# A change to a kernel

A Trainium2 kernel in Tile for eight cores. Each change is traced through the code before it is run; then its result is given, and at the end why.

## The inputs

From the reference program:

~~~python
kernel_name = 'mk_xattn_seq_d1_seqx_r8_48d724'
~~~

The reference program's inputs, by name, type and shape, before any split over the cores:

~~~text
x: bfloat16 [8, 256, 128]
ctx_768: bfloat16 [8, 1601, 96]
L0_xattn_wq1: bfloat16 [128, 1024]
L0_xattn_wk1: bfloat16 [128, 1024]
L0_xattn_wv1: bfloat16 [128, 1024]
L0_xattn_wo1: bfloat16 [1024, 128]
L0_xattn_bo1: bfloat16 [128]
L0_xattn_g1: bfloat16 [128]
L0_xattn_b1: bfloat16 [128]
L0_xattn_wq2: bfloat16 [128, 1024]
L0_xattn_wk2: bfloat16 [96, 1024]
L0_xattn_wv2: bfloat16 [96, 1024]
L0_xattn_wo2: bfloat16 [1024, 128]
L0_xattn_bo2: bfloat16 [128]
L0_xattn_g2: bfloat16 [128]
L0_xattn_b2: bfloat16 [128]
L0_xattn_w_ff1: bfloat16 [128, 1024]
L0_xattn_b_ff1: bfloat16 [1024]
L0_xattn_w_ff2: bfloat16 [512, 128]
L0_xattn_b_ff2: bfloat16 [128]
L0_xattn_g3: bfloat16 [128]
L0_xattn_b3: bfloat16 [128]
~~~

## The kernel

This version passes the check below. Lines that stand in the diff are not repeated here, as marked.

~~~python
# ... lines 1 to 8 stand in the diff
def kernel(tc, ins, outs):
    nc = tc.nc
    out = outs[0]
    W = {k[len("L0_xattn_"):]: v for k, v in ins.items() if k.startswith("L0_xattn_")}
    x_d = ins["x"][0, :, :]
    c_d = ins["ctx_768"][0, :, :]
# ... lines 15 to 322 stand in the diff
~~~

## The check

Each version is built for the chip and then run in the instruction-level simulator with its race detector on. The run must end, and the outputs must be finite and agree with the reference within bounds. A version can fail by a data race, a semaphore race, a deadlock, NaN or inf, wrong values, a read of memory that it has not written, or a refusal by the build. The simulator fills memory that was never written with NaN and refuses most reads of bytes that still belong to an earlier tile. Tile gives a tile its slot at its first write; tiles of one tag take their slots in the order in which the code first writes them, while other ready work may be reordered; a deadlock over slots is found when the kernel is built.

## Change 1, to the kernel above

~~~diff
--- before.py
+++ after.py
@@ -1,8 +1,10 @@
 from concourse import bass, mybir
 BF = mybir.dt.bfloat16
 F32 = mybir.dt.float32
+I32 = mybir.dt.int32
 ACTF = mybir.ActivationFunctionType
 OP = mybir.AluOpType
+AX = mybir.AxisListType
 ALL = ("core_a", "core_b", "hbm")
 def input_shard_spec():
     return {"x": (ALL, None, None), "ctx_768": (ALL, None, None)}
@@ -15,308 +17,452 @@
     with (
         tc.sbuf_pool(name="const", bufs=1) as cp,
         tc.sbuf_pool(name="work", bufs=3) as wp,
-        tc.psum_pool(name="big", bufs=2) as bigp,
-        tc.psum_pool(name="acc", bufs=2) as accp,
+        tc.psum_pool(name="am", bufs=1) as amp,
     ):
-        x_sb = cp.tile([128, 2, 128], BF, name="x_sb")
-        vt = cp.tile([128, 128], BF, name="vt")
-        ident = cp.tile([128, 128], BF, name="ident")
-        wq1 = cp.tile([128, 1024], BF, name="wq1")
-        wk1 = cp.tile([128, 1024], BF, name="wk1")
-        wv1 = cp.tile([128, 1024], BF, name="wv1")
-        wq2 = cp.tile([128, 1024], BF, name="wq2")
-        wk2 = cp.tile([96, 1024], BF, name="wk2")
-        wv2 = cp.tile([96, 1024], BF, name="wv2")
-        wo1 = cp.tile([128, 8, 128], BF, name="wo1")
-        wo2 = cp.tile([128, 8, 128], BF, name="wo2")
-        wf1 = cp.tile([128, 1024], BF, name="wf1")
-        wf2 = cp.tile([128, 4, 128], BF, name="wf2")
-        cst = cp.tile([128, 12, 96], BF, name="cst")
-        ctl = cp.tile([65, 96], BF, name="ctl")
-        nc.sync.dma_start(out=x_sb[:], in_=x_d.rearrange("(t p) d -> p t d", p=128))
-        nc.gpsimd.memset(vt[:], 0.0)
-        nc.gpsimd.memset(ident[:], 0.0)
-        nc.gpsimd.affine_select(out=ident[:], in_=ident[:], compare_op=OP.not_equal, fill=1.0,
-                                base=0, pattern=[[-1, 128]], channel_multiplier=1)
-        nc.scalar.dma_start(out=wq1[:], in_=W["wq1"][:, :])
+        def ct(shape, dt, name):
+            return cp.tile(shape, dt, name=name)
+        x_sb = ct([128, 2, 128], BF, "x_sb")
+        vt = ct([128, 128], BF, "vt")
+        ident = ct([128, 128], BF, "ident")
+        zw = ct([128, 512], BF, "zw")
+        wq1 = ct([128, 1024], BF, "wq1")
+        wk1 = ct([128, 1024], BF, "wk1")
+        wv1 = ct([128, 1024], BF, "wv1")
+        wq2 = ct([128, 1024], BF, "wq2")
+        wk2 = ct([96, 1024], BF, "wk2")
+        wv2 = ct([96, 1024], BF, "wv2")
+        wo1 = ct([128, 8, 128], BF, "wo1")
+        wo2 = ct([128, 8, 128], BF, "wo2")
+        wf1 = ct([128, 1024], BF, "wf1")
+        wf2 = ct([128, 4, 128], BF, "wf2")
+        cst = ct([128, 12, 96], BF, "cst")
+        ctl = ct([65, 96], BF, "ctl")
+        neg_half = ct([128, 2], F32, "neg_half")
+        ones = ct([128, 1], F32, "ones")
+        vcol = ct([128, 17], F32, "vcol")
+        rall = ct([128, 2, 2, 16], F32, "rall")
+        hT = ct([128, 256], BF, "hT")
+        qT1 = ct([128, 8, 256], BF, "qT1")
+        kT1 = ct([128, 8, 256], BF, "kT1")
+        v1 = ct([128, 2, 16, 65], BF, "v1")
+        condT = ct([96, 1601], BF, "condT")
+        ctz = ct([96, 2, 128], BF, "ctz")
+        wqT = ct([128, 8, 128], BF, "wqT")
+        wkT = ct([128, 8, 96], BF, "wkT")
+        A = ct([128, 16, 96], BF, "A")
+        V2 = ct([128, 12, 16, 65], BF, "V2")
+        V2t = ct([128, 16, 65], BF, "V2t")
+        Vl = ct([128, 16, 65], BF, "Vl")
+        x1 = ct([128, 2, 128], F32, "x1")
+        x2 = ct([128, 2, 128], F32, "x2")
+        h2T = ct([128, 2, 128], BF, "h2T")
+        h3T = ct([128, 2, 128], BF, "h3T")
+        QT = ct([96, 2, 16, 128], BF, "QT")
+        et = ct([128, 2, 8, 128], BF, "et")
+        el = ct([128, 2, 16], BF, "el")
+        oT = ct([128, 2, 8, 128], BF, "oT")
+        y = ct([128, 2, 128], BF, "y")
+        every = ct([128, 8, 256], BF, "every")
+        V2tv = V2t[:].rearrange("p (a b) c -> p a b c", b=2)
+        Av = A[:].rearrange("p (a b) c -> p a b c", b=2)
+        wv2p = wv2[:].rearrange("k (a b d) -> k a b d", b=2, d=64)
+        nc.sync.dma_start(out=x_sb[:], in_=x_d.rearrange("(p t) d -> p t d", t=2))
+        nc.sync.dma_start(out=cst[:], in_=c_d[0:1536, :].rearrange("(p c) d -> p c d", c=12))
+        nc.sync.dma_start(out=wv2[:], in_=W["wv2"][:, :])
+        nc.sync.dma_start(out=wq1[:], in_=W["wq1"][:, :])
         nc.sync.dma_start(out=wk1[:], in_=W["wk1"][:, :])
-        for i, n in enumerate(["g1", "b1", "g2", "b2", "g3", "b3"]):
-            nc.sync.dma_start(out=vt[i:i + 1, :], in_=W[n][:].unsqueeze(0))
-        nc.sync.dma_start(out=vt[6:14, :], in_=W["b_ff1"][:].rearrange("(a b) -> a b", b=128))
-        for i, n in enumerate(["bo1", "bo2", "b_ff2"]):
-            nc.sync.dma_start(out=vt[14 + i:15 + i, :], in_=W[n][:].unsqueeze(0))
-        nc.sync.dma_start(out=cst[:], in_=c_d[0:1536, :].rearrange("(p c) d -> p c d", c=12))
+        nc.sync.dma_start(out=wv1[:], in_=W["wv1"][:, :])
+        nc.sync.dma_start(out=wq2[:], in_=W["wq2"][:, :])
+        nc.sync.dma_start(out=wk2[:], in_=W["wk2"][:, :])
         nc.sync.dma_start(out=ctl[:], in_=c_d[1536:1601, :])
-        nc.scalar.dma_start(out=wv1[:], in_=W["wv1"][:, :])
-        nc.scalar.dma_start(out=wq2[:], in_=W["wq2"][:, :])
-        nc.sync.dma_start(out=wk2[:], in_=W["wk2"][:, :])
-        nc.sync.dma_start(out=wv2[:], in_=W["wv2"][:, :])
         nc.sync.dma_start(out=wo1[:], in_=W["wo1"][:, :].rearrange("(c p) d -> p c d", p=128))
         nc.sync.dma_start(out=wo2[:], in_=W["wo2"][:, :].rearrange("(c p) d -> p c d", p=128))
         nc.sync.dma_start(out=wf1[:], in_=W["w_ff1"][:, :])
         nc.sync.dma_start(out=wf2[:], in_=W["w_ff2"][:, :].rearrange("(c p) d -> p c d", p=128))
-        half_t = cp.tile([128, 2], F32, name="half_t")
-        nc.gpsimd.memset(half_t[:], -0.5)
-        vcol = cp.tile([128, 17], F32, name="vcol")
-        rall = cp.tile([128, 2, 2, 16], F32, name="rall")
+        nc.vector.memset(zw[:], 0.0)
+        nc.vector.memset(vt[:], 0.0)
+        nc.gpsimd.memset(ident[:], 0.0)
+        nc.gpsimd.affine_select(out=ident[:], in_=ident[:], compare_op=OP.not_equal, fill=1.0,
+                                base=0, pattern=[[-1, 128]], channel_multiplier=1)
+        for i, n in enumerate(["g1", "b1", "g2", "b2", "g3", "b3"]):
+            nc.gpsimd.dma_start(out=vt[i:i + 1, :], in_=W[n][:].unsqueeze(0))
+        nc.gpsimd.memset(neg_half[:], -0.5)
+        nc.gpsimd.dma_start(out=vt[6:14, :], in_=W["b_ff1"][:].rearrange("(a b) -> a b", b=128))
+        for i, n in enumerate(["bo1", "bo2", "b_ff2"]):
+            nc.gpsimd.dma_start(out=vt[14 + i:15 + i, :], in_=W[n][:].unsqueeze(0))
+        nc.vector.memset(ones[:], 1.0)
+        nc.vector.memset(v1[:, :, :, 64:65], 1.0)
+        nc.vector.memset(ctz[:], 0.0)
+        nc.vector.memset(V2[:, :, :, 64:65], 1.0)
+        nc.vector.memset(V2t[:, :, 64:65], 0.0)
+        nc.vector.memset(V2tv[0:64, :, 0, 64:65], 1.0)
+        nc.vector.memset(V2tv[64:128, :, 1, 64:65], 1.0)
+        nc.vector.memset(Vl[:, :, 64:65], 1.0)
         def sel(r):
             return ident[:, r:r + 1].to_broadcast([128, 128])
-        def acc_tile(name):
-            return accp.tile([128, 512], F32, name=name, tag="acc")
+        def acc_tile(name, shape=(128, 512), dt=F32):
+            return amp.tile(list(shape), dt, name=name, tag="acc")
+        def misc_tile(name, shape=(128, 512), dt=F32):
+            return amp.tile(list(shape), dt, name=name, tag="misc")
+        pools = {}
+        def m2_tile(name, shape=(128, 512), dt=F32):
+            return pools["m2"].tile(list(shape), dt, name=name, tag="m2")
+        def s1_tile(name, shape=(128, 2, 512), dt=F32):
+            return pools["s1"].tile(list(shape), dt, name=name, tag="s1")
         def big_tile(name):
-            return bigp.tile([128, 3, 512], F32, name=name, tag="big")
+            return pools["big"].tile([128, 3, 512], F32, name=name, tag="big")
+        def ccopy(eng, o, i):
+            if eng == "a":
+                nc.scalar.copy(o, i)
+            else:
+                nc.vector.tensor_copy(o, i)
         def ln_stats(src, mv):
             st = wp.tile([128, 6], F32, name="bnst")
             nc.vector.bn_stats(out=st[:], in_=src)
             nc.vector.bn_aggr(out=mv, in_=st[:])
-        def ln_rstd(mv, rs, n):
+        def ln_rstd(var, rs, n):
             ve = wp.tile([128, 2], F32, name="ve")
-            nc.gpsimd.tensor_scalar(out=ve[:, 0:n], in0=mv, scalar1=1e-5, scalar2=None, op0=OP.add)
-            nc.gpsimd.tensor_tensor(out=rs, in0=ve[:, 0:n], in1=half_t[:, 0:n], op=OP.pow)
-        def ln_norm_T(src, mean, rs, gi, hT_out):
+            nc.vector.tensor_scalar(out=ve[:, 0:n], in0=var, scalar1=1e-5, scalar2=None, op0=OP.add)
+            nc.gpsimd.tensor_tensor(out=rs, in0=ve[:, 0:n], in1=neg_half[:, 0:n], op=OP.pow)
+        def ln_norm(src, mean, rs):
             nrm = wp.tile([128, 128], BF, name="nrm")
             nc.vector.tensor_scalar(out=nrm[:], in0=src, scalar1=mean, scalar2=rs, op0=OP.subtract, op1=OP.mult)
-            pt = accp.tile([128, 128], BF, name="pt", tag="acc")
+            return nrm
+        def ln_T(nrm, gi, hT_out, ptile):
+            pt = ptile("pt", (128, 128), BF)
             nc.tensor.transpose(pt[:], nrm[:], ident[:])
             nc.vector.tensor_scalar(out=hT_out, in0=pt[:], scalar1=vcol[:, gi:gi + 1], scalar2=vcol[:, gi + 1:gi + 2],
                                     op0=OP.mult, op1=OP.add)
-        pv = accp.tile([128, 128], BF, name="pv", tag="acc")
-        nc.tensor.transpose(pv[:], vt[:], ident[:])
-        nc.vector.tensor_copy(vcol[:], pv[:, 0:17])
-        hT = cp.tile([128, 256], BF, name="hT")
-        mv1 = cp.tile([128, 2, 2], F32, name="mv1")
-        rs1 = cp.tile([128, 2], F32, name="rs1")
-        for t in range(2):
-            ln_stats(x_sb[:, t, :], mv1[:, t, :])
-        ln_rstd(mv1[:, :, 1], rs1[:], 2)
-        for t in range(2):
-            ln_norm_T(x_sb[:, t, :], mv1[:, t, 0:1], rs1[:, t:t + 1], 0, hT[:, t * 128:(t + 1) * 128])
-        qT1 = cp.tile([128, 8, 256], BF, name="qT1")
-        kT1 = cp.tile([128, 8, 256], BF, name="kT1")
-        v1 = cp.tile([128, 2, 16, 65], BF, name="v1")
-        nc.gpsimd.memset(v1[:, :, :, 64:65], 1.0)
-        for pp in range(4):
-            pq = big_tile("pq")
-            for i in range(2):
-                p = 2 * pp + i
-                nc.tensor.matmul(pq[:, 0, i * 256:(i + 1) * 256], lhsT=wq1[:, p * 128:(p + 1) * 128], rhs=hT[:], start=True, stop=True)
-                nc.tensor.matmul(pq[:, 1, i * 256:(i + 1) * 256], lhsT=wk1[:, p * 128:(p + 1) * 128], rhs=hT[:], start=True, stop=True)
-            nc.scalar.copy(qT1[:, 2 * pp:2 * pp + 2, :].rearrange("p a b -> p (a b)"), pq[:, 0, :])
-            nc.vector.tensor_copy(kT1[:, 2 * pp:2 * pp + 2, :].rearrange("p a b -> p (a b)"), pq[:, 1, :])
-        for c in range(2):
-            pb = big_tile("pvv")
-            for j in range(2):
-                nc.tensor.matmul(pb[:, j, :], lhsT=hT[:, c * 128:(c + 1) * 128], rhs=wv1[:, j * 512:(j + 1) * 512], start=True, stop=True)
-            nc.vector.tensor_copy(v1[:, c, :, 0:64], pb[:, 0:2, :].rearrange("p a (h d) -> p (a h) d", d=64))
-        condT = cp.tile([96, 1601], BF, name="condT")
-        ctz = cp.tile([96, 2, 128], BF, name="ctz")
-        nc.gpsimd.memset(ctz[:], 0.0)
-        for c0, n in ((0, 6), (6, 6)):
-            pc = bigp.tile([96, 2, 1024], BF, name="pc", tag="big")
-            for i in range(n):
-                nc.tensor.transpose(pc[:, 0, i * 128:(i + 1) * 128], cst[:, c0 + i, :], ident[:])
-            nc.vector.tensor_copy(condT[:, c0 * 128:(c0 + n) * 128], pc[:, 0, 0:n * 128])
-        pc2 = accp.tile([96, 128], BF, name="pc2", tag="acc")
-        nc.tensor.transpose(pc2[:, 0:65], ctl[:], ident[0:65, 0:65])
-        nc.vector.tensor_copy(condT[:, 1536:1601], pc2[:, 0:65])
-        nc.gpsimd.tensor_copy(ctz[:, 0, 0:64], condT[:, 1536:1600])
-        nc.gpsimd.tensor_copy(ctz[:, 1, 64:128], condT[:, 1536:1600])
-        wqT = cp.tile([128, 8, 128], BF, name="wqT")
-        wkT = cp.tile([128, 8, 96], BF, name="wkT")
-        pw = bigp.tile([128, 2, 1024], BF, name="pw", tag="big")
-        for p in range(8):
-            nc.tensor.transpose(pw[:, 0, p * 128:(p + 1) * 128], wq2[:, p * 128:(p + 1) * 128], ident[:])
-        for p in range(8):
-            nc.tensor.transpose(pw[:, 1, p * 96:(p + 1) * 96], wk2[:, p * 128:(p + 1) * 128], ident[0:96, 0:96])
-        nc.vector.tensor_copy(wqT[:].rearrange("p a b -> p (a b)"), pw[:, 0, :])
-        nc.vector.tensor_copy(wkT[:].rearrange("p a b -> p (a b)"), pw[:, 1, 0:768])
-        A = cp.tile([128, 16, 96], BF, name="A")
-        Av = A[:].rearrange("p (a b) c -> p a b c", b=2)
-        for q4 in range(2):
-            pa = big_tile("pa")
-            for i in range(4):
-                p = q4 * 4 + i
-                for par in range(2):
-                    nc.tensor.matmul(pa[:, par, i * 96:(i + 1) * 96], lhsT=wqT[par * 64:(par + 1) * 64, p, :],
-                                     rhs=wkT[par * 64:(par + 1) * 64, p, :], start=True, stop=True)
-            for par in range(2):
-                nc.vector.tensor_copy(Av[:, q4 * 4:q4 * 4 + 4, par, :], pa[:, par, 0:384].rearrange("p (a c) -> p a c", c=96))
-        V2 = cp.tile([128, 12, 16, 65], BF, name="V2")
-        V2t = cp.tile([128, 16, 65], BF, name="V2t")
-        Vl = cp.tile([128, 16, 65], BF, name="Vl")
-        nc.gpsimd.memset(V2[:, :, :, 64:65], 1.0)
-        V2tv = V2t[:].rearrange("p (a b) c -> p a b c", b=2)
-        nc.gpsimd.memset(V2t[:, :, 64:65], 0.0)
-        nc.gpsimd.memset(V2tv[0:64, :, 0, 64:65], 1.0)
-        nc.gpsimd.memset(V2tv[64:128, :, 1, 64:65], 1.0)
-        nc.gpsimd.memset(Vl[:, :, 64:65], 1.0)
-        wv2p = wv2[:].rearrange("k (a b d) -> k a b d", b=2, d=64)
-        def v2_proj(j):
-            for c0 in range(0, 12, 3):
-                pb = big_tile("pv2")
-                for i in range(3):
-                    nc.tensor.matmul(pb[:, i, :], lhsT=condT[:, (c0 + i) * 128:(c0 + i + 1) * 128],
-                                     rhs=wv2[:, j * 512:(j + 1) * 512], start=True, stop=True)
-                nc.vector.tensor_copy(V2[:, c0:c0 + 3, 8 * j:8 * j + 8, 0:64],
-                                      pb[:].rearrange("p a (h d) -> p a h d", d=64))
-        def v2_tail():
-            for par in range(2):
-                pb = acc_tile("pt2")
-                nc.tensor.matmul(pb[:], lhsT=ctz[:, par, :], rhs=wv2p[:, :, par, :], start=True, stop=True)
-                nc.vector.tensor_copy(V2tv[:, :, par, 0:64], pb[:].rearrange("p (h d) -> p h d", d=64))
-            for j in range(2):
-                pb = acc_tile("pl2")
-                nc.tensor.matmul(pb[:], lhsT=condT[:, 1600:1601].to_broadcast([96, 128]), rhs=wv2[:, j * 512:(j + 1) * 512], start=True, stop=True)
-                nc.vector.tensor_copy(Vl[:, 8 * j:8 * j + 8, 0:64], pb[:].rearrange("p (h d) -> p h d", d=64))
-        x1 = cp.tile([128, 2, 128], F32, name="x1")
-        x2 = cp.tile([128, 2, 128], F32, name="x2")
-        h2T = cp.tile([128, 2, 128], BF, name="h2T")
-        h3T = cp.tile([128, 2, 128], BF, name="h3T")
-        QT = cp.tile([96, 2, 16, 128], BF, name="QT")
-        def out_proj(on, wo, t, brow, xres):
-            oT = wp.tile([128, 8, 128], BF, name="oT")
-            po = accp.tile([128, 1024], BF, name="po", tag="acc")
-            for i in range(8):
-                nc.tensor.transpose(po[:, i * 128:(i + 1) * 128], on[:, i * 128:(i + 1) * 128], ident[:])
-            nc.vector.tensor_copy(oT[:].rearrange("p a b -> p (a b)"), po[:])
-            ps = acc_tile("ps")
-            nc.tensor.matmul(ps[:, 0:128], lhsT=sel(brow), rhs=vt[:], start=True, stop=False)
-            if xres is not None:
-                nc.tensor.matmul(ps[:, 0:128], lhsT=ident[:], rhs=xres, start=False, stop=False)
-            for i in range(8):
-                nc.tensor.matmul(ps[:, 0:128], lhsT=oT[:, i, :], rhs=wo[:, i, :], start=False, stop=(i == 7))
-            return ps
-        def self_half(t):
-            on = wp.tile([128, 1024], BF, name="on")
-            for g in range(4):
-                sc = big_tile("sc1")
-                scv = sc[:].rearrange("p b (c a q) -> p b c a q", c=2, a=2)
-                for c in range(2):
-                    for i in range(2):
-                        p = 2 * g + i
-                        for par in range(2):
-                            sl = slice(par * 64, par * 64 + 64)
-                            nc.tensor.matmul(scv[:, par, c, i, :], lhsT=kT1[sl, p, c * 128:(c + 1) * 128],
-                                             rhs=qT1[sl, p, t * 128:(t + 1) * 128], start=True, stop=True)
-                e1 = wp.tile([128, 2, 2, 2, 128], BF, name="e1")
-                nc.scalar.activation(e1[:].rearrange("p a b c d -> p (a b c d)"), sc[:, 0:2, :].rearrange("p a b -> p (a b)"), ACTF.Exp, scale=0.125)
-                ac = acc_tile("ac1")
-                first = True
-                for c in range(2):
-                    for i in range(2):
-                        for par in range(2):
-                            hh = 2 * i + par
-                            nc.tensor.matmul(ac[:, hh * 65:(hh + 1) * 65], lhsT=e1[:, par, c, i, :], rhs=v1[:, c, 4 * g + hh, :],
-                                             start=first, stop=(c == 1), skip_group_check=True)
-                            first = False
-                acv = ac[:, 0:260].rearrange("p (h d) -> p h d", d=65)
-                rr = rall[:, 0, t, 4 * g:4 * g + 4]
-                nc.vector.reciprocal(rr, acv[:, :, 64])
-                nc.vector.tensor_tensor(out=on[:, g * 256:(g + 1) * 256].rearrange("p (h d) -> p h d", d=64), in0=acv[:, :, 0:64],
-                                        in1=rr.unsqueeze(2).to_broadcast([128, 4, 64]), op=OP.mult)
-            ps = out_proj(on, wo1, t, 14, x_sb[:, t, :])
-            nc.vector.tensor_copy(x1[:, t, :], ps[:, 0:128])
+        def ln_full(src, gi, hT_out, ptile):
             mv = wp.tile([128, 2], F32, name="mv")
             rs = wp.tile([128, 1], F32, name="rs")
-            ln_stats(x1[:, t, :], mv[:])
+            ln_stats(src, mv[:])
             ln_rstd(mv[:, 1:2], rs[:], 1)
-            ln_norm_T(x1[:, t, :], mv[:, 0:1], rs[:], 2, h2T[:, t, :])
-            for g in range(4):
-                pq = acc_tile("pq2")
+            nrm = ln_norm(src, mv[:, 0:1], rs[:])
+            ln_T(nrm, gi, hT_out, ptile)
+        def cond_T(c0, n, eng, ptile):
+            pc = ptile("pc", (96, 1024), BF)
+            for i in range(n):
+                nc.tensor.transpose(pc[:, i * 128:(i + 1) * 128], cst[:, c0 + i, :], ident[:])
+            ccopy(eng, condT[:, c0 * 128:(c0 + n) * 128], pc[:, 0:n * 128])
+        def cond_tail(ptile):
+            pc = ptile("pc2", (96, 128), BF)
+            nc.tensor.transpose(pc[:, 0:65], ctl[:], ident[0:65, 0:65])
+            nc.vector.tensor_copy(condT[:, 1536:1601], pc[:, 0:65])
+            nc.gpsimd.tensor_copy(ctz[:, 0, 0:64], condT[:, 1536:1600])
+            nc.gpsimd.tensor_copy(ctz[:, 1, 64:128], condT[:, 1536:1600])
+        def v2_chunk(j, c, eng, ptile):
+            pb = ptile("pv2")
+            nc.tensor.matmul(pb[:], lhsT=condT[:, c * 128:(c + 1) * 128],
+                             rhs=wv2[:, j * 512:(j + 1) * 512], start=True, stop=True)
+            ccopy(eng, V2[:, c, 8 * j:8 * j + 8, 0:64], pb[:].rearrange("p (h d) -> p h d", d=64))
+        def v2_tail(par, eng, ptile):
+            pb = ptile("pt2")
+            nc.tensor.matmul(pb[:], lhsT=ctz[:, par, :], rhs=wv2p[:, :, par, :], start=True, stop=True)
+            ccopy(eng, V2tv[:, :, par, 0:64], pb[:].rearrange("p (h d) -> p h d", d=64))
+        def v2_last(j, eng, ptile):
+            pb = ptile("pl2")
+            nc.tensor.matmul(pb[:], lhsT=condT[:, 1600:1601].to_broadcast([96, 128]), rhs=wv2[:, j * 512:(j + 1) * 512], start=True, stop=True)
+            ccopy(eng, Vl[:, 8 * j:8 * j + 8, 0:64], pb[:].rearrange("p (h d) -> p h d", d=64))
+        def w2_T(which, p0, n, eng, ptile):
+            rows, src, dst = (128, wq2, wqT) if which == "q" else (96, wk2, wkT)
+            pw = ptile("pw", (128, 1024), BF)
+            for i in range(n):
+                nc.tensor.transpose(pw[:, i * rows:(i + 1) * rows], src[:, (p0 + i) * 128:(p0 + i + 1) * 128], ident[0:rows, 0:rows])
+            ccopy(eng, dst[:, p0:p0 + n, :].rearrange("p a b -> p (a b)"), pw[:, 0:n * rows])
+        def a_build(p0, eng, ptile):
+            for par in range(2):
+                pa = ptile("pa")
                 for i in range(4):
-                    nc.tensor.matmul(pq[0:96, i * 128:(i + 1) * 128], lhsT=A[:, 4 * g + i, :], rhs=h2T[:, t, :], start=True, stop=True)
-                nc.vector.tensor_copy(QT[:, t, 4 * g:4 * g + 4, :].rearrange("p a b -> p (a b)"), pq[0:96, :])
-        def cross_half(t):
-            on = wp.tile([128, 1024], BF, name="on")
-            el = wp.tile([128, 16], BF, name="el")
-            et = wp.tile([128, 8, 128], BF, name="et")
+                    nc.tensor.matmul(pa[:, i * 96:(i + 1) * 96], lhsT=wqT[par * 64:(par + 1) * 64, p0 + i, :],
+                                     rhs=wkT[par * 64:(par + 1) * 64, p0 + i, :], start=True, stop=True)
+                ccopy(eng[par], Av[:, p0:p0 + 4, par, :], pa[:, 0:384].rearrange("p (a c) -> p a c", c=96))
+        def qk_proj(g, ptq, ptk):
+            pq = ptq("pq")
+            for i in range(2):
+                nc.tensor.matmul(pq[:, i * 256:(i + 1) * 256], lhsT=wq1[:, (2 * g + i) * 128:(2 * g + i + 1) * 128], rhs=hT[:], start=True, stop=True)
+            nc.scalar.copy(qT1[:, 2 * g:2 * g + 2, :].rearrange("p a b -> p (a b)"), pq[:])
+            pk = ptk("pk")
+            for i in range(2):
+                nc.tensor.matmul(pk[:, i * 256:(i + 1) * 256], lhsT=wk1[:, (2 * g + i) * 128:(2 * g + i + 1) * 128], rhs=hT[:], start=True, stop=True)
+            nc.vector.tensor_copy(kT1[:, 2 * g:2 * g + 2, :].rearrange("p a b -> p (a b)"), pk[:])
+        def v1_proj(c, j, eng, ptile):
+            pb = ptile("pv1")
+            nc.tensor.matmul(pb[:], lhsT=hT[:, c * 128:(c + 1) * 128], rhs=wv1[:, j * 512:(j + 1) * 512], start=True, stop=True)
+            ccopy(eng, v1[:, c, 8 * j:8 * j + 8, 0:64], pb[:].rearrange("p (h d) -> p h d", d=64))
+        def self_scores(t, g, ptile, neg=None):
+            sc = ptile("sc1")
+            scv = sc[:, 0:2, :].rearrange("p b (c a q) -> p b c a q", c=2, a=2)
+            for c in range(2):
+                for i in range(2):
+                    p = 2 * g + i
+                    for par in range(2):
+                        sl = slice(par * 64, par * 64 + 64)
+                        nc.tensor.matmul(scv[:, par, c, i, :], lhsT=kT1[sl, p, c * 128:(c + 1) * 128],
+                                         rhs=qT1[sl, p, t * 128:(t + 1) * 128], start=True, stop=neg is None)
+                        if neg is not None:
+                            nc.tensor.matmul(scv[:, par, c, i, :], lhsT=neg["sel"][:, 2 * p + par:2 * p + par + 1].to_broadcast([128, 128]),
+                                             rhs=neg["mT"][:], start=False, stop=True)
+            e1 = wp.tile([128, 2, 2, 2, 128], BF, name="e1", bufs=4)
+            nc.scalar.activation(e1[:].rearrange("p a b c d -> p (a b c d)"), sc[:, 0:2, :].rearrange("p a b -> p (a b)"), ACTF.Exp, scale=0.125)
+            return e1
+        def self_pv(t, g, e1, on, ptile):
+            ac = ptile("ac1")
+            first = True
+            for c in range(2):
+                for i in range(2):
+                    for par in range(2):
+                        hh = 2 * i + par
+                        nc.tensor.matmul(ac[:, hh * 65:(hh + 1) * 65], lhsT=e1[:, par, c, i, :], rhs=v1[:, c, 4 * g + hh, :],
+                                         start=first, stop=(c == 1), skip_group_check=True)
+                        first = False
+            acv = ac[:, 0:260].rearrange("p (h d) -> p h d", d=65)
+            rr = rall[:, 0, t, 4 * g:4 * g + 4]
+            nc.vector.reciprocal(rr, acv[:, :, 64])
+            nc.vector.tensor_tensor(out=on[:, g * 256:(g + 1) * 256].rearrange("p (h d) -> p h d", d=64), in0=acv[:, :, 0:64],
+                                    in1=rr.unsqueeze(2).to_broadcast([128, 4, 64]), op=OP.mult)
+        def o_T(on, t, i0, n, eng, ptile):
+            po = ptile("po", (128, 1024), BF)
+            for i in range(n):
+                nc.tensor.transpose(po[:, i * 128:(i + 1) * 128], on[:, (i0 + i) * 128:(i0 + i + 1) * 128], ident[:])
+            ccopy(eng, oT[:, t, i0:i0 + n, :].rearrange("p a b -> p (a b)"), po[:, 0:n * 128])
+        def o_proj(ps, wo, t, i0, n, brow=None, xres=None):
+            if brow is not None:
+                nc.tensor.matmul(ps, lhsT=sel(brow), rhs=vt[:], start=True, stop=False)
+            if xres is not None:
+                nc.tensor.matmul(ps, lhsT=ident[:], rhs=xres, start=False, stop=False)
+            for i in range(i0, i0 + n):
+                nc.tensor.matmul(ps, lhsT=oT[:, t, i, :], rhs=wo[:, i, :], start=False, stop=(i == 7))
+        def q2_proj(t, g, eng, ptile):
+            pq = ptile("pq2")
+            for i in range(4):
+                nc.tensor.matmul(pq[0:96, i * 128:(i + 1) * 128], lhsT=A[:, 4 * g + i, :], rhs=h2T[:, t, :], start=True, stop=True)
+            ccopy(eng, QT[:, t, 4 * g:4 * g + 4, :].rearrange("p a b -> p (a b)"), pq[0:96, :])
+        def last_scores(t, g2, ptile, neg=None):
+            pl = ptile("pl")
+            for i in range(8):
+                h = 8 * g2 + i
+                nc.tensor.matmul(pl[:, i:i + 1], lhsT=QT[:, t, h, :], rhs=condT[:, 1600:1601], start=True, stop=True)
+            src = pl[:, 0:8]
+            if neg is not None:
+                ls = wp.tile([128, 8], F32, name="ls")
+                nc.vector.tensor_tensor(out=ls[:], in0=src, in1=neg["nm"][:, 8 * g2:8 * g2 + 8], op=OP.add)
+                src = ls[:]
+            nc.scalar.activation(el[:, t, 8 * g2:8 * g2 + 8], src, ACTF.Exp, scale=0.125)
+        def tail_scores(t, g2, ptile, neg=None):
             QTv = QT[:, t].rearrange("k (a b) q -> k a b q", b=2)
-            def tails():
-                pl = acc_tile("pl")
-                for h in range(16):
-                    nc.tensor.matmul(pl[:, h:h + 1], lhsT=QT[:, t, h, :], rhs=condT[:, 1600:1601], start=True, stop=True)
-                nc.scalar.activation(el[:], pl[:, 0:16], ACTF.Exp, scale=0.125)
-                sc = big_tile("sct")
-                for j in range(2):
-                    for par in range(2):
-                        nc.tensor.matmul(sc[:, j, :], lhsT=ctz[:, par, :], rhs=QTv[:, 4 * j:4 * j + 4, par, :],
-                                         start=(par == 0), stop=(par == 1))
-                nc.scalar.activation(et[:].rearrange("p a b -> p (a b)"), sc[:, 0:2, :].rearrange("p a b -> p (a b)"), ACTF.Exp, scale=0.125)
-            tails()
-            for g in range(4):
-                ac = acc_tile("ac2")
-                first = True
-                for c0 in range(0, 12, 3):
-                    sc = big_tile("sc2")
-                    for i in range(3):
-                        c = c0 + i
-                        nc.tensor.matmul(sc[:, i, :], lhsT=condT[:, c * 128:(c + 1) * 128],
-                                         rhs=QT[:, t, 4 * g:4 * g + 4, :], start=True, stop=True)
-                    e2 = wp.tile([128, 3, 4, 128], BF, name="e2", bufs=4)
-                    nc.scalar.activation(e2[:].rearrange("p a b c -> p (a b c)"), sc[:].rearrange("p a b -> p (a b)"), ACTF.Exp, scale=0.125)
-                    for i in range(3):
-                        for hh in range(4):
-                            nc.tensor.matmul(ac[:, hh * 65:(hh + 1) * 65], lhsT=e2[:, i, hh, :], rhs=V2[:, c0 + i, 4 * g + hh, :],
-                                             start=first, stop=False, skip_group_check=True)
-                            first = False
+            sc = ptile("sct")
+            for par in range(2):
+                nc.tensor.matmul(sc[:], lhsT=ctz[:, par, :], rhs=QTv[:, 4 * g2:4 * g2 + 4, par, :],
+                                 start=(par == 0), stop=(par == 1 and neg is None), skip_group_check=True)
+            if neg is not None:
+                for i in range(4):
+                    p = 4 * g2 + i
+                    nc.tensor.matmul(sc[:, i * 128:(i + 1) * 128],
+                                     lhsT=neg["sel"][:, 2 * p:2 * p + 2].unsqueeze(2).to_broadcast([128, 2, 64]),
+                                     rhs=neg["mT"][:], start=False, stop=True, skip_group_check=True)
+            nc.scalar.activation(et[:, t, 4 * g2:4 * g2 + 4, :].rearrange("p a b -> p (a b)"), sc[:], ACTF.Exp, scale=0.125)
+        def x_scores(t, g, k, neg=None):
+            sc = big_tile("sc2")
+            for i in range(3):
+                c = 3 * k + i
+                nc.tensor.matmul(sc[:, i, :], lhsT=condT[:, c * 128:(c + 1) * 128],
+                                 rhs=QT[:, t, 4 * g:4 * g + 4, :], start=True, stop=neg is None, skip_group_check=neg is not None)
+                if neg is not None:
+                    for hh in range(4):
+                        h = 4 * g + hh
+                        nc.tensor.matmul(sc[:, i, hh * 128:(hh + 1) * 128], lhsT=neg["sel"][:, h:h + 1].to_broadcast([128, 128]),
+                                         rhs=neg["mT"][:], start=False, stop=True, skip_group_check=True)
+            return sc
+        def x_exp(sc):
+            e2 = wp.tile([128, 3, 4, 128], BF, name="e2", bufs=4)
+            nc.scalar.activation(e2[:].rearrange("p a b c -> p (a b c)"), sc[:].rearrange("p a b -> p (a b)"), ACTF.Exp, scale=0.125)
+            return e2
+        def x_pv(ac, e2, g, k):
+            for i in range(3):
                 for hh in range(4):
-                    h = 4 * g + hh
-                    nc.tensor.matmul(ac[:, hh * 65:(hh + 1) * 65], lhsT=et[:, h // 2, :], rhs=V2t[:, h, :],
-                                     start=False, stop=True, skip_group_check=True)
-                tl = wp.tile([128, 4, 65], F32, name="tl")
-                nc.gpsimd.tensor_tensor(out=tl[:], in0=Vl[:, 4 * g:4 * g + 4, :],
-                                        in1=el[:, 4 * g:4 * g + 4].unsqueeze(2).to_broadcast([128, 4, 65]), op=OP.mult)
-                fs = wp.tile([128, 4, 65], F32, name="fs")
-                nc.vector.tensor_tensor(out=fs[:], in0=ac[:, 0:260].rearrange("p (h d) -> p h d", d=65), in1=tl[:], op=OP.add)
-                rr = rall[:, 1, t, 4 * g:4 * g + 4]
-                nc.vector.reciprocal(rr, fs[:, :, 64])
-                nc.vector.tensor_tensor(out=on[:, g * 256:(g + 1) * 256].rearrange("p (h d) -> p h d", d=64), in0=fs[:, :, 0:64],
-                                        in1=rr.unsqueeze(2).to_broadcast([128, 4, 64]), op=OP.mult)
-            ps = out_proj(on, wo2, t, 15, None)
-            nc.vector.tensor_tensor(out=x2[:, t, :], in0=ps[:, 0:128], in1=x1[:, t, :], op=OP.add)
-        y = cp.tile([128, 2, 128], BF, name="y")
-        def ffn_half(t):
-            mv = wp.tile([128, 2], F32, name="mv")
-            rs = wp.tile([128, 1], F32, name="rs")
-            ln_stats(x2[:, t, :], mv[:])
-            ln_rstd(mv[:, 1:2], rs[:], 1)
-            ln_norm_T(x2[:, t, :], mv[:, 0:1], rs[:], 4, h3T[:, t, :])
-            a_s = wp.tile([128, 512], F32, name="a_s")
-            gg = wp.tile([128, 512], F32, name="gg")
-            for k in (1, 0):
-                pf = acc_tile("pf")
+                    nc.tensor.matmul(ac[:, hh * 65:(hh + 1) * 65], lhsT=e2[:, i, hh, :], rhs=V2[:, 3 * k + i, 4 * g + hh, :],
+                                     start=(k == 0 and i == 0 and hh == 0), stop=False, skip_group_check=True)
+        def x_close(ac, t, g, on):
+            for hh in range(4):
+                h = 4 * g + hh
+                nc.tensor.matmul(ac[:, hh * 65:(hh + 1) * 65], lhsT=et[:, t, h // 2, :], rhs=V2t[:, h, :],
+                                 start=False, stop=True, skip_group_check=True)
+            tl = wp.tile([128, 4, 65], F32, name="tl")
+            nc.gpsimd.tensor_tensor(out=tl[:], in0=Vl[:, 4 * g:4 * g + 4, :],
+                                    in1=el[:, t, 4 * g:4 * g + 4].unsqueeze(2).to_broadcast([128, 4, 65]), op=OP.mult)
+            fs = wp.tile([128, 4, 65], F32, name="fs")
+            nc.vector.tensor_tensor(out=fs[:], in0=ac[:, 0:260].rearrange("p (h d) -> p h d", d=65), in1=tl[:], op=OP.add)
+            rr = rall[:, 1, t, 4 * g:4 * g + 4]
+            nc.vector.reciprocal(rr, fs[:, :, 64])
+            nc.vector.tensor_tensor(out=on[:, g * 256:(g + 1) * 256].rearrange("p (h d) -> p h d", d=64), in0=fs[:, :, 0:64],
+                                    in1=rr.unsqueeze(2).to_broadcast([128, 4, 64]), op=OP.mult)
+        def ff1(t, k, ps):
+            for i in range(4):
+                nc.tensor.matmul(ps[:, i * 128:(i + 1) * 128], lhsT=vt[:], rhs=sel(6 + 4 * k + i),
+                                 start=(i == 0), stop=False, skip_group_check=True)
+            def main():
                 for i in range(4):
                     f = 4 * k + i
-                    o = pf[:, i * 128:(i + 1) * 128]
-                    nc.tensor.matmul(o, lhsT=vt[:], rhs=sel(6 + f), start=True, stop=False)
-                    nc.tensor.matmul(o, lhsT=wf1[:, f * 128:(f + 1) * 128], rhs=h3T[:, t, :], start=False, stop=True)
-                nc.vector.tensor_copy(gg[:] if k else a_s[:], pf[:])
-            return a_s, gg
-        def ffn_out(t, a_s, gg):
-            ge = wp.tile([128, 512], F32, name="ge")
-            nc.scalar.activation(ge[:], gg[:], ACTF.Gelu)
+                    nc.tensor.matmul(ps[:, i * 128:(i + 1) * 128], lhsT=wf1[:, f * 128:(f + 1) * 128], rhs=h3T[:, t, :],
+                                     start=False, stop=True, skip_group_check=True)
+            return main
+        def ff2(t, a_src, ge, ptile):
             u = wp.tile([128, 4, 128], BF, name="u")
-            nc.vector.tensor_tensor(out=u[:].rearrange("p a b -> p (a b)"), in0=a_s[:], in1=ge[:], op=OP.mult)
-            po = acc_tile("pff")
+            po = ptile("pff")
             nc.tensor.matmul(po[:, 0:128], lhsT=sel(16), rhs=vt[:], start=True, stop=False)
+            nc.vector.tensor_tensor(out=u[:].rearrange("p a b -> p (a b)"), in0=a_src, in1=ge, op=OP.mult)
             for i in range(4):
                 nc.tensor.matmul(po[:, 0:128], lhsT=u[:, i, :], rhs=wf2[:, i, :], start=False, stop=(i == 3))
             nc.vector.tensor_tensor(out=y[:, t, :], in0=po[:, 0:128], in1=x2[:, t, :], op=OP.add)
-        self_half(0)
-        self_half(1)
-        v2_tail()
-        v2_proj(0)
-        v2_proj(1)
-        cross_half(0)
-        f0 = ffn_half(0)
-        cross_half(1)
-        f1 = ffn_half(1)
-        ffn_out(0, *f0)
-        ffn_out(1, *f1)
-        every = cp.tile([128, 8, 256], BF, name="every")
+        on_s = [ct([128, 1024], BF, f"on_s{t}") for t in range(2)]
+        on_x = [ct([128, 1024], BF, f"on_x{t}") for t in range(2)]
+        with (
+            tc.psum_pool(name="s1", bufs=2) as s1p,
+            tc.psum_pool(name="m2", bufs=2) as m2p,
+        ):
+            pools["s1"], pools["m2"] = s1p, m2p
+            s1b = lambda name, shape=(128, 512), dt=F32: s1p.tile(list(shape), dt, name=name, tag="s1")
+            wt = s1_tile("warm")
+            for i in range(10):
+                nc.tensor.matmul(wt[:, 0, :], lhsT=zw[:, 0:128], rhs=zw[:], start=True, stop=True)
+            mv1 = ct([128, 2, 2], F32, "mv1")
+            rs1 = ct([128, 2], F32, "rs1")
+            for t in range(2):
+                ln_stats(x_sb[:, t, :], mv1[:, t, :])
+            ln_rstd(mv1[:, :, 1], rs1[:], 2)
+            nrm1 = [ln_norm(x_sb[:, t, :], mv1[:, t, 0:1], rs1[:, t:t + 1]) for t in range(2)]
+            cond_T(0, 6, "a", m2_tile)
+            cond_T(6, 6, "a", m2_tile)
+            pv = misc_tile("pv", (128, 128), BF)
+            nc.tensor.transpose(pv[:], vt[:], ident[:])
+            nc.vector.tensor_copy(vcol[:], pv[:, 0:17])
+            ln_T(nrm1[0], 0, hT[:, 0:128], acc_tile)
+            ln_T(nrm1[1], 0, hT[:, 128:256], misc_tile)
+            e_s = {}
+            fill = []
+            for c in range(0, 12):
+                fill.append(lambda c=c: v2_chunk(0, c, "av"[c % 2], m2_tile))
+            def pop(n=1):
+                for _ in range(n):
+                    if fill:
+                        fill.pop(0)()
+            pop(4)
+            for g in range(4):
+                qk_proj(g, acc_tile, misc_tile)
+                e_s[0, g] = self_scores(0, g, s1_tile)
+                if g == 0:
+                    for c in range(2):
+                        for j in range(2):
+                            v1_proj(c, j, "v", m2_tile)
+                if g == 1:
+                    w2_T("q", 0, 8, "v", m2_tile)
+                    w2_T("k", 0, 8, "v", m2_tile)
+                if g >= 1:
+                    self_pv(0, g - 1, e_s[0, g - 1], on_s[0], acc_tile)
+                if g == 2:
+                    a_build(0, "vv", m2_tile)
+                pop(1)
+            e_s[1, 0] = self_scores(1, 0, s1_tile)
+            self_pv(0, 3, e_s[0, 3], on_s[0], acc_tile)
+            o_T(on_s[0], 0, 0, 6, "v", misc_tile)
+            o_T(on_s[0], 0, 6, 2, "v", misc_tile)
+            ps = acc_tile("ps1")
+            o_proj(ps[:, 0:128], wo1, 0, 0, 8, 14, x_sb[:, 0, :])
+            for g in range(1, 4):
+                e_s[1, g] = self_scores(1, g, s1_tile)
+            ln_full(ps[:, 0:128], 2, h2T[:, 0, :], misc_tile)
+            nc.vector.tensor_copy(x1[:, 0, :], ps[:, 0:128])
+            q2_proj(0, 0, "a", misc_tile)
+            pop(2)
+            a_build(4, "vv", m2_tile)
+            pop(20)
+            cond_tail(m2_tile)
+        with tc.psum_pool(name="big", bufs=2, reuse_waits="tile") as bigp:
+            pools["big"] = bigp
+            F = {}
+            def add(step, f):
+                F.setdefault(step, []).append(f)
+            for j, sp in enumerate((0, 4, 5, 6)):
+                add(sp, lambda j=j: self_pv(1, j, e_s[1, j], on_s[1], misc_tile))
+            for g, sp in ((1, 0), (2, 4), (3, 8)):
+                add(sp, lambda g=g: q2_proj(0, g, "v", misc_tile))
+            add(1, lambda: v2_tail(0, "v", misc_tile))
+            add(1, lambda: tail_scores(0, 0, misc_tile))
+            add(2, lambda: v2_tail(1, "v", misc_tile))
+            add(2, lambda: last_scores(0, 0, misc_tile))
+            add(3, lambda: v2_last(0, "v", misc_tile))
+            for c, sp in enumerate((4, 5, 5, 6, 6, 7, 7, 8, 8, 9, 10, 10)):
+                add(sp, lambda c=c: v2_chunk(1, c, "v", misc_tile))
+            add(9, lambda: tail_scores(0, 1, misc_tile))
+            add(10, lambda: last_scores(0, 1, misc_tile))
+            add(11, lambda: v2_last(1, "v", misc_tile))
+            add(7, lambda: o_T(on_s[1], 1, 0, 8, "v", misc_tile))
+            def b_oproj():
+                ps = misc_tile("ps1")
+                o_proj(ps[:, 0:128], wo1, 1, 0, 8, 14, x_sb[:, 1, :])
+                nc.vector.tensor_copy(x1[:, 1, :], ps[:, 0:128])
+            add(9, b_oproj)
+            add(11, lambda: ln_full(x1[:, 1, :], 2, h2T[:, 1, :], misc_tile))
+            for g in range(4):
+                add(12 + g, lambda g=g: q2_proj(1, g, "v", misc_tile))
+            add(16, lambda: last_scores(1, 0, misc_tile))
+            add(17, lambda: tail_scores(1, 0, misc_tile))
+            add(18, lambda: last_scores(1, 1, misc_tile))
+            add(19, lambda: tail_scores(1, 1, misc_tile))
+            add(20, lambda: o_T(on_x[0], 0, 0, 8, "v", misc_tile))
+            def a_oproj():
+                ps = misc_tile("ps2")
+                o_proj(ps[:, 0:128], wo2, 0, 0, 8, 15)
+                nc.vector.tensor_tensor(out=x2[:, 0, :], in0=ps[:, 0:128], in1=x1[:, 0, :], op=OP.add)
+            add(21, a_oproj)
+            add(22, lambda: ln_full(x2[:, 0, :], 4, h3T[:, 0, :], misc_tile))
+            gg0 = ct([128, 512], F32, "gg0")
+            as0 = ct([128, 512], F32, "as0")
+            def a_ff1(k, dst):
+                ps = misc_tile("pf")
+                ff1(0, k, ps)()
+                nc.vector.tensor_copy(dst[:], ps[:])
+            add(25, lambda: a_ff1(1, gg0))
+            add(26, lambda: a_ff1(0, as0))
+            for g in range(3):
+                add(21 + 4 * g, lambda g=g: o_T(on_x[1], 1, 2 * g, 2, "v", misc_tile))
+            steps = [(t, g, k) for t in range(2) for g in range(4) for k in range(4)]
+            scs = {}
+            scs[0] = x_scores(*steps[0])
+            scs[1] = x_scores(*steps[1])
+            for s, (t, g, k) in enumerate(steps):
+                if k == 0:
+                    ac = acc_tile("ac2")
+                e2 = x_exp(scs.pop(s))
+                if s + 2 < 32:
+                    scs[s + 2] = x_scores(*steps[s + 2])
+                for f in F.get(s, ()):
+                    f()
+                x_pv(ac, e2, g, k)
+                if k == 3:
+                    x_close(ac, t, g, on_x[t])
+            big_a = big_tile("tail_a")
+            big_b = big_tile("tail_b")
+            po = big_a[:, 0, 0:128]
+            o_proj(po, wo2, 1, 0, 6, 15)
+            m_g = ff1(1, 1, big_b[:, 0, :])
+            m_a = ff1(1, 0, big_b[:, 1, :])
+            ge0 = ct([128, 512], F32, "ge0")
+            ge1 = ct([128, 512], F32, "ge1")
+            nc.scalar.activation(ge0[:], gg0[:], ACTF.Gelu)
+            o_T(on_x[1], 1, 6, 2, "v", misc_tile)
+            o_proj(po, wo2, 1, 6, 2)
+            nc.vector.tensor_tensor(out=x2[:, 1, :], in0=po, in1=x1[:, 1, :], op=OP.add)
+            ln_full(x2[:, 1, :], 4, h3T[:, 1, :], misc_tile)
+            m_g()
+            m_a()
+            nc.scalar.activation(ge1[:], big_b[:, 0, :], ACTF.Gelu)
+            ff2(0, as0[:], ge0[:], acc_tile)
+            ff2(1, big_b[:, 1, :], ge1[:], misc_tile)
         yf = y[:].rearrange("p a b -> p (a b)")
         with tc.collective(replica_groups=[list(range(8))], shared_outs=[every[:]], sems=1) as cc:
             (recv,) = cc.sems
             cc.remote_dma_broadcast_einops(every[:], yf, remote_sem=recv, repeat="R p f -> S p R f")
             cc.wait_inc(recv, 16, acquire=[every[:]])
-        nc.sync.dma_start(out=out[:, :, :].rearrange("r (t p) d -> p r t d", p=128), in_=every[:].rearrange("p r (t d) -> p r t d", t=2))
+        nc.sync.dma_start(out=out[:, :, :].rearrange("r (p t) d -> p r (t d)", t=2), in_=every[:])
~~~

### Trace

1. The hunks in order.
 - Header: `I32`, `AX` added as names.
 - Pools: `big`/`acc` go; `am` (bufs=1, tags `acc`, `misc`), then scoped `s1`+`m2`, then scoped `big` with `reuse_waits="tile"`.
 - Constants: all made through `ct`; new `zw`, `ones`, `on_s*`, `on_x*`, `gg0`, `as0`, `ge0`, `ge1`; `half_t` becomes `neg_half`; `et`, `el`, `oT` move to const with a `t` axis.
 - Loads: `x_sb` is now `"(p t) d -> p t d"`; the `vt` rows load from GpSimd; memsets move to Vector.
 - Helpers: LN split up; projections cut to one bank each; optional `neg` masks, never passed.
 - Schedule: phase 1 with `fill`, phase 2 with the step table `F`, then a tail.
 - Output: the store becomes `"r (p t) d -> p r (t d)"`.

2. PSUM space. `am` holds acc+misc = 2 banks. Phase 1: `s1` is 2 x [128,2,512] F32 = 4 banks, `m2` 2 banks, 8 in all. Phase 2: `big` 2 x 3 = 6, again 8. The bf16 tiles (128,1024) are 2048 bytes, one bank. It fits exactly. SBUF const sums to roughly 117 KB and work to about 30 KB, far below 208 KiB.

3. Token layout. Tile `t`, partition `p` holds token 2p+t. Keys and queries come from the same `hT`, and the self softmax sums over all 256 keys with no mask, so order does not matter. `y[p,t,:]` goes to row 2p+t in the store; with t stride 128 and d count 128, (t d) is one run of 256, matching `every[p, r, 0:256]`. Consistent.

4. `vt`: Vector memset over the whole tile, then row DMAs 0–5, 6–13, 14–16. Row DMAs overlap the memset's bytes, so Tile orders them. `pv` transposes all of it; rows 17 up are zero. No NaN.

5. Could a bufs=1 tag deadlock? Phase 1, `acc`: `pt`, then per g `pq`, `ac1`; each is read out before the next is written. `ps1` stays live over `self_scores(1,1..3)` and `ln_full`, but those use s1 and misc; its last read is the `x1` copy, and no later phase-1 acc tile exists. Phase 2, `acc`: only `ac2`, live steps 4g to 4g+3; every filler asks for `misc_tile`. Each filler finishes its misc tile before the next opens one; `a_oproj` and `b_oproj` read `ps` before returning. `ff2(0)` takes acc after the last `x_close`. No cycle.

6. `e1` has 4 buffers. Writes: (0,0)…(0,3), (1,0)…(1,3). (1,0) needs the slot of (0,0), read by `self_pv(0,0)` emitted at g=1. (1,3) needs (0,3), whose `self_pv(0,3)` is emitted before it. The four t=1 tiles then live until steps 0, 4, 5, 6; no further `e1` is written. `nrm1` holds two of three `nrm` slots until the two `ln_T` calls. Closed.

7. `big` has two slots and scores run two ahead. Step 0: exp of scs[0], then scs[2] takes its slot. Step 29 writes scs[31]; `tail_a`, `tail_b` come after the exps of 30 and 31. Closed.

8. Is `QT` ready for scores issued two steps early? (0,1,0) is step 4, issued at s=2; `q2_proj(0,1)` at 0. (0,2,0) issued at 6, projection at 4. (0,3,0) issued at 10, projection at 8. (1,0,0) issued at 14, projection at 12 with `h2T[:,1]` from step 11; (1,3,0) issued at 26, projection at 15. All earlier in program order.

9. `V2`, j=0: pops 4+4+2+20 empty the twelve chunks before phase 2. j=1: step 8 needs chunks 0–2, made at 4,5,5; step 9 needs 3–5, made at 6,6,7; step 10 needs 6–8, made at 7,8,8; step 11 needs 9–11, made at 9,10,10. Fillers run before `x_pv` in a step, so this holds.

10. Tail data. `x_close(0,0)` at step 3 reads `et` (step 1), `V2t` (1, 2), `el` (2), `Vl` 0–7 (step 3, before it). g=2 closes at 11: `et` 9, `el` 10, `Vl` 8–15 at 11. For t=1, close at 19: `last_scores(1,0)` 16, `tail_scores(1,0)` 17; the second halves at 18 and 19. `cond_tail` fills `ctz` and `condT` 1536–1600 before phase 2. Covered.

11. `oT` reuse. `oT[:,1]` is self at 7, read at 9, then cross at 21, 25, 29 and the tail. `on_x[1]` group g closes at 19+4g and is transposed at 21+4g, columns 256g to 256g+255. `on_x[0]` is complete at 15, transposed at 20. Right.

12. Accumulation bits. `ff1` starts only at i=0 and writes the other three column blocks with start=False. The Trainium skill's PSUM page says the first matmul's clear covers the whole 2 KiB bank, so those blocks overwrite and `main` then adds. `big_b` banks 0 and 1 hold separate groups, and `big_a` bank 0 stays open between the `o_proj` calls with nothing else written there. `x_pv` starts once at k=0,i=0,hh=0. `tail_scores` starts the whole bank at par=0.

13. Row tiles sharing a bank? `a_build` reads weights at partitions 0–63 for par 0 and 64–127 for par 1, but into separate `pa` tiles. `self_scores` puts par in its own bank. Same-bank row-tile writes, which the PSUM page calls a collision, do not occur: reuse of an `m2` bank waits for the copy out.

14. Operand legality. `ve` and `rs`: Vector then GpSimd, SBUF only. `ln_full(ps…)` reads one PSUM input. `ff2(1)` multiplies PSUM `big_b[:,1,:]` by SBUF `ge1`; `y` and `x2` add one PSUM and one SBUF operand. GpSimd never sees PSUM. The warm matmuls use zeroed `zw` and their output is not read. `ones` is unused.

15. Phase change: the banks of `s1`, `m2` pass to `big`. Their readers (`e1` exps, copies) precede in code. What `reuse_waits="tile"` does inside the builder is not printed; by name it makes reuse wait per tile, and no printed line shows an unordered reuse.

16. Weighing: every checked read has an earlier writer and every slot a releasing reader. The riskiest new access is `x_scores` writing banks formerly held by `s1`/`m2`, closed by the pool's reuse waits; next is the step-11 use of `V2` chunks 9–11, closed by the (9, 10, 10) entries. The forecast is a pass.

Verdict before the run: it passes the check (chance of passing: 86 in 100).

### Result

The version passed the check.

## Why change 1 passed

A near version read memory that it had not written, or went out of bounds:

~~~text
concourse.bass_interp.WorkerFailure: Worker process crashed during simulation: 1 (exit code 1), 2 (exit code 1), 3 (exit code 1), 4 (exit code 1), 5 (exit code 1), 6 (exit code 1), 7 (exit code 1), 8 (exit code 1)
Worker 1 raised RuntimeError: Attempt to read data for sbuf tensor QT_139 (id: 42) accessed memory that's uninitialized
(The other workers' errors are in this exception's `raised`, and on stderr.)
~~~

From that version to this one (the hunks that bear on the fault; one other is left out):

~~~diff
--- before.py
+++ after.py
@@ -381,48 +381,41 @@
         with tc.psum_pool(name="big", bufs=2, reuse_waits="tile") as bigp:
             pools["big"] = bigp
-            F = []
-            def add(f):
-                F.append(f)
-            add(lambda: self_pv(1, 0, e_s[1, 0], on_s[1], misc_tile))
-            add(lambda: q2_proj(0, 1, "v", misc_tile))
-            for par in range(2):
-                add(lambda par=par: v2_tail(par, "v", misc_tile))
-            add(lambda: v2_last(0, "v", misc_tile))
-            add(lambda: last_scores(0, 0, misc_tile))
-            add(lambda: tail_scores(0, 0, misc_tile))
-            for g in range(1, 4):
-                add(lambda g=g: self_pv(1, g, e_s[1, g], on_s[1], misc_tile))
-            for c in range(12):
-                add(lambda c=c: v2_chunk(1, c, "v", misc_tile))
-                if c == 2:
-                    add(lambda: q2_proj(0, 2, "v", misc_tile))
-                if c == 6:
-                    add(lambda: q2_proj(0, 3, "v", misc_tile))
-                    add(lambda: v2_last(1, "v", misc_tile))
-                if c == 9:
-                    add(lambda: last_scores(0, 1, misc_tile))
-                    add(lambda: tail_scores(0, 1, misc_tile))
-            st = {}
-            add(lambda: o_T(on_s[1], 1, 0, 8, "v", misc_tile))
+            F = {}
+            def add(step, f):
+                F.setdefault(step, []).append(f)
+            for j, sp in enumerate((0, 4, 5, 6)):
+                add(sp, lambda j=j: self_pv(1, j, e_s[1, j], on_s[1], misc_tile))
+            for g, sp in ((1, 0), (2, 4), (3, 8)):
+                add(sp, lambda g=g: q2_proj(0, g, "v", misc_tile))
+            add(1, lambda: v2_tail(0, "v", misc_tile))
+            add(1, lambda: tail_scores(0, 0, misc_tile))
+            add(2, lambda: v2_tail(1, "v", misc_tile))
+            add(2, lambda: last_scores(0, 0, misc_tile))
+            add(3, lambda: v2_last(0, "v", misc_tile))
+            for c, sp in enumerate((4, 5, 5, 6, 6, 7, 7, 8, 8, 9, 10, 10)):
+                add(sp, lambda c=c: v2_chunk(1, c, "v", misc_tile))
+            add(9, lambda: tail_scores(0, 1, misc_tile))
+            add(10, lambda: last_scores(0, 1, misc_tile))
+            add(11, lambda: v2_last(1, "v", misc_tile))
+            add(7, lambda: o_T(on_s[1], 1, 0, 8, "v", misc_tile))
             def b_oproj():
                 ps = misc_tile("ps1")
                 o_proj(ps[:, 0:128], wo1, 1, 0, 8, 14, x_sb[:, 1, :])
                 nc.vector.tensor_copy(x1[:, 1, :], ps[:, 0:128])
-            add(b_oproj)
-            add(lambda: ln_full(x1[:, 1, :], 2, h2T[:, 1, :], misc_tile))
+            add(9, b_oproj)
+            add(11, lambda: ln_full(x1[:, 1, :], 2, h2T[:, 1, :], misc_tile))
             for g in range(4):
-                add(lambda g=g: q2_proj(1, g, "v", misc_tile))
-            nA = len(F)
-            add(lambda: last_scores(1, 0, misc_tile))
-            add(lambda: tail_scores(1, 0, misc_tile))
-            add(lambda: last_scores(1, 1, misc_tile))
-            add(lambda: tail_scores(1, 1, misc_tile))
-            add(lambda: o_T(on_x[0], 0, 0, 8, "v", misc_tile))
+                add(12 + g, lambda g=g: q2_proj(1, g, "v", misc_tile))
+            add(16, lambda: last_scores(1, 0, misc_tile))
+            add(17, lambda: tail_scores(1, 0, misc_tile))
+            add(18, lambda: last_scores(1, 1, misc_tile))
+            add(19, lambda: tail_scores(1, 1, misc_tile))
+            add(20, lambda: o_T(on_x[0], 0, 0, 8, "v", misc_tile))
             def a_oproj():
                 ps = misc_tile("ps2")
                 o_proj(ps[:, 0:128], wo2, 0, 0, 8, 15)
                 nc.vector.tensor_tensor(out=x2[:, 0, :], in0=ps[:, 0:128], in1=x1[:, 0, :], op=OP.add)
-            add(a_oproj)
-            add(lambda: ln_full(x2[:, 0, :], 4, h3T[:, 0, :], misc_tile))
+            add(21, a_oproj)
+            add(22, lambda: ln_full(x2[:, 0, :], 4, h3T[:, 0, :], misc_tile))
             gg0 = ct([128, 512], F32, "gg0")
             as0 = ct([128, 512], F32, "as0")
@@ -444,18 +438,9 @@
                 if s + 2 < 32:
                     scs[s + 2] = x_scores(*steps[s + 2])
-                if s < 15:
-                    want = nA * (s + 1) // 15
-                elif s < 16:
-                    want = nA
-                else:
-                    want = nA + min(len(F) - nA, s - 15)
-                while done < want:
-                    F[done]()
-                    done += 1
+                for f in F.get(s, ()):
+                    f()
                 x_pv(ac, e2, g, k)
                 if k == 3:
                     x_close(ac, t, g, on_x[t])
-                    if t == 1 and g < 3:
-                        o_T(on_x[1], 1, 2 * g, 2, "v", misc_tile)
             big_a = big_tile("tail_a")
             big_b = big_tile("tail_b")
~~~

The likeliest place to break was a `QT` head group read by `x_scores` two steps before its own step. In the loop, `scs[s + 2] = x_scores(*steps[s + 2])` stands before the fillers of step s, so a projection placed at step s comes after that read.

In the near version fillers were paced by `want = nA * (s + 1) // 15`, with nA = 34. `q2_proj(0, 2)` sat at index 13 and needed want of at least 14. At s=5 want is 13; at s=6 it is 15. But at s=6 `x_scores` for step 8, (0, 2, 0), is issued first and reads `QT[:, 0, 8:12, :]`. Nothing had written those heads. That fits the message's "accessed memory that's uninitialized" for `QT_139`. The message names only the tensor; the head group follows from this count, as the other groups arrive in time: (0, 1) at s=0, (0, 3) at s=8, (1, 0) at s=13.

Now `((1, 0), (2, 4), (3, 8))` puts the projections at steps 0, 4, 8, before `x_scores` first reads them at s=2, 6, 10. The t=1 groups at 12 to 15 precede its reads from 14, 18, 22, 26. The rule, from code and message: Tile takes dependencies from code order, so a read written ahead of its producer waits for nothing.

The trace in hindsight. The forecast was right. Step 8 decided it: its issue steps 6, 10, 14, 26 and projection steps 4, 8, 12, 15 recount correctly, and it covers the very read that broke the near version. Step 16 ranked the PSUM handover first, though the near run broke at `QT`.

Two statements are too wide. Step 1, "memsets move to Vector": `ident` and `neg_half` are still memset on GpSimd. Step 16, "every slot a releasing reader": the `warm` tile has no reader, as step 14 itself says; only its matmuls touch it.

Step 15 rested on the name `reuse_waits="tile"`, not on printed builder code. The pass settles that the simulator accepted that reuse here, and says nothing of a chip run.

To carry over. When filler work is interleaved into a loop that issues reads two steps ahead, compute for each producer the step it lands on and check that it is strictly before the step that issues the read, counting whether fillers run before or after that issue.
